# Mamba selective-scan block with layer norms and a SiLU-gated FFN

A Trainium2 kernel in raw Bass, and a series of changes to it. Each change is traced through the code, then its result is given.

The kernel walks rows of 1024 tokens as two 512-token chunks, with a peeled first row, a hardware loop over the middle rows and a peeled last row. Each compute engine runs its own stream of 16 "quads" per chunk. The vector engine scans 64 channel-block and state pairs, the scalar engine makes the decays in PSUM, the Pool engine makes the drive terms, and the tensor engine transposes the states and sums them with C. The side tables `PE_SIDE`, `ACT_SIDE` and `DVE_SIDE` place the next chunk's projections and the previous chunk's output projection and FFN between the scan steps, sharing the banks `bx` and `by`. Only semaphores order the engines: most producers add a fixed number of increments per chunk, and `k.count(per, i)` turns "item i of chunk k" into an absolute value to wait for.

## The inputs

The reference program's inputs, by name, type and shape:

~~~text
L0_attn_x: float32 [8, 1024, 256]
L0_attn_W_in: float32 [1024, 256]
L0_attn_conv_w: float32 [512, 4]
L0_attn_conv_b: float32 [512]
L0_attn_W_xproj: float32 [48, 512]
L0_attn_W_dt: float32 [512, 16]
L0_attn_b_dt: float32 [512]
L0_attn_A_log: float32 [512, 16]
L0_attn_D_skip: float32 [512]
L0_attn_W_out: float32 [256, 512]
L0_ffn_w_gate: int32 [768, 256]
L0_ffn_w_up: int32 [768, 256]
L0_ffn_w_down: int32 [256, 768]
~~~

## The kernel

This version passes the check below.

~~~python
from contextlib import ExitStack
import concourse.bass as bass
from concourse import mybir
P = 128
T = 512
TB = T // P
TS = 32
DM = 256
DI = 512
CB = DI // P
N = 16
R = 16
KW = 4
HD = 768
HB = HD // P
DH = DM // P
EPS = 1e-5
QUADS = CB * N // 4
STEPS = CB * N
EXP_LN_SET = "natural_log_exp_and_others"
ALU = mybir.AluOpType
ACT = mybir.ActivationFunctionType
F32 = mybir.dt.float32
I32 = mybir.dt.int32
PE_SIDE = {
    (0, 0): [("xi", 0)], (0, 1): [("gT", 0)], (0, 2): [("xi", 1)], (0, 3): [("gT", 1)],
    (1, 0): [("xi", 2)], (1, 1): [("gT", 2)], (1, 2): [("xi", 3)], (1, 3): [("gT", 3)],
    (2, 0): [("z", 0)], (2, 1): [("out", 0)], (2, 3): [("z", 1)],
    (3, 0): [("out", 1)], (3, 1): [("z", 2)], (3, 3): [("z", 3)],
    (4, 0): [("out", 2)], (4, 2): [("out", 3)], (5, 1): [("xproj", 0)],
    (5, 3): [("x1T", 0)], (6, 0): [("dt", 0)], (6, 1): [("dt", 1), ("x1T", 1)],
    (6, 2): [("dt", 2)], (6, 3): [("dt", 3)],
    (7, 1): [("gate", 0)], (7, 3): [("up", 0)], (8, 1): [("gate", 1)], (8, 3): [("up", 1)],
    (9, 1): [("gate", 2)], (9, 3): [("up", 2)], (10, 1): [("gate", 3)], (10, 3): [("up", 3)],
    (11, 1): [("gate", 4)], (11, 3): [("up", 4)], (12, 1): [("gate", 5)], (12, 3): [("up", 5)],
    (13, 2): [("down", 0)], (14, 0): [("down", 1)], (14, 2): [("down", 2)], (15, 1): [("down", 3)],
}
ACT_SIDE = {
    (0, 1): [("xi", 0)], (0, 2): [("gT", 0)], (0, 3): [("xi", 1)],
    (1, 0): [("gT", 1)], (1, 1): [("xi", 2)], (1, 2): [("gT", 2)], (1, 3): [("xi", 3)],
    (2, 0): [("gT", 3)], (2, 1): [("z", 0)], (3, 0): [("z", 1)], (3, 2): [("z", 2)],
    (4, 0): [("z", 3)],
    (5, 2): [("xproj", 0)], (6, 0): [("x1T", 0)], (6, 2): [("x1T", 1)],
    (7, 2): [("tanh", 0)], (8, 2): [("tanh", 1)], (9, 2): [("tanh", 2)], (10, 2): [("tanh", 3)],
    (11, 2): [("tanh", 4)], (12, 2): [("tanh", 5)],
    (13, 0): [("log", 0)], (14, 2): [("log", 1)],
}
SILU_QUAD = 4
SILU_ORDER = [
    ("side", 0), ("decay", 0), ("hT", 0), ("decay", 1), ("hT", 1), ("side", 1), ("decay", 2), ("side", 2),
    ("decay", 3), ("side", 3),
    ("u", 0), ("u", 1), ("hT", 2), ("u", 2), ("u", 3), ("hT", 3), ("sz", 0), ("sz", 1), ("hT", 4),
    ("sz", 2), ("sz", 3), ("decay", 4), ("side", 4), ("decay", 5), ("hT", 5), ("side", 5),
    ("decay", 6), ("hT", 6), ("side", 6), ("decay", 7), ("hT", 7), ("side", 7),
]
DVE_SIDE = {
    (0, 0): [("dt_half", 1)], (0, 2): [("conv", 0, 0)], (0, 3): [("conv", 0, 1)],
    (1, 0): [("conv", 1, 0), ("gate_y", 3)],
    (1, 1): [("conv", 1, 1)],
    (1, 2): [("norm2", 0), ("conv", 2, 0)], (1, 3): [("conv", 2, 1)],
    (2, 0): [("conv", 3, 0)], (2, 1): [("conv", 3, 1)], (2, 3): [("r1", 0)],
    (3, 1): [("r1", 1)], (4, 1): [("r1", 2)], (4, 3): [("r1", 3)], (5, 0): [("norm1", 0)],
    (5, 1): [("gate_y", 0)], (6, 1): [("xb", 0)], (6, 2): [("xb", 1)],
    (6, 3): [("xb", 2)], (7, 0): [("xb", 3)], (7, 1): [("min", 0)],
    (7, 3): [("gs", 0)], (8, 1): [("hid", 0)], (8, 3): [("gs", 1)], (9, 1): [("gate_y", 1), ("hid", 1)],
    (9, 3): [("gs", 2)], (10, 1): [("hid", 2)], (10, 3): [("gs", 3)], (11, 1): [("hid", 3)],
    (11, 3): [("gs", 4)], (12, 1): [("hid", 4)], (12, 3): [("gs", 5)], (13, 1): [("hid", 5), ("gate_y", 2)],
    (13, 3): [("dt_half", 0), ("min", 1)],
    (14, 0): [("r2", 0)], (14, 2): [("r2", 1)], (15, 0): [("r2", 2)], (15, 2): [("r2", 3)],
}
class Chunk:
    def __init__(self, row, half):
        self.row, self.half = row, half
    def __add__(self, d):
        return Chunk(self.row, self.half + d)
    @property
    def parity(self):
        return self.half % 2
    def count(self, per, i):
        return self.row * (2 * per) + (self.half * per + i)
    def tokens(self):
        return self.row * (2 * T) + self.half * T
def wait(eng, sem, value):
    if not isinstance(value, int) or value > 0:
        eng.wait_ge(sem, value)
def decay_bank(parity, i):
    return (i + parity) % 3
def decay_before(parity, i):
    if i >= 3:
        return i - 3
    bank = decay_bank(parity, i)
    return max(j for j in range(STEPS) if decay_bank(1 - parity, j) == bank) - STEPS
def mamba_ffn(nc, x, xT, W_inT, conv_w, conv_b, W_xT, W_dtT, b_dt, A_log, D_skip, W_outT,
              w_gT, w_uT, w_dT, out):
    ROWS = x.shape[0] // (2 * T)
    bc_dram = nc.dram_tensor("bc_scratch", [2 * N, T], F32, kind="Internal").ap()
    with ExitStack() as ctx:
        def sb(name, shape, dt=F32):
            return ctx.enter_context(nc.sbuf_tensor(name, shape, dt))
        def pb(name):
            return ctx.enter_context(nc.psum_tensor(name, [P, 512], F32))
        def sem(name):
            return ctx.enter_context(nc.semaphore(name))
        w_in = sb("w_in", [P, DH, 2 * DI])
        w_x = sb("w_x", [P, CB, R + 2 * N])
        w_dt = sb("w_dt", [R, DI])
        w_out = sb("w_out", [P, CB, DM])
        w_g = sb("w_g", [P, DH, HD])
        w_u = sb("w_u", [P, DH, HD])
        w_d = sb("w_d", [P, HB, DM])
        cw = sb("cw", [P, CB, KW])
        cbias = sb("cbias", [P, CB])
        bdt = sb("bdt", [P, CB])
        dsk = sb("dsk", [P, CB])
        a_neg = sb("a_neg", [P, CB, N])
        ident = sb("ident", [P, P])
        diag_d = sb("diag_d", [P, CB, P])
        of_token = sb("of_token", [P, TS])
        half_neg = sb("half_neg", [P, TB])
        eps = sb("eps", [P, TB])
        spare = sb("spare", [P, 1])
        xt = sb("xt", [P, 2, DH, T])
        res = sb("res", [P, TB, DM])
        xi = sb("xi", [P, 2, KW - 1 + T])
        hist = sb("hist", [P, CB, KW - 1])
        acc = sb("acc", [P, CB, T])
        u = sb("u", [P, 2, CB, T])
        dt = sb("dt", [P, CB, T])
        dtu = sb("dtu", [P, CB, T])
        sz = sb("sz", [P, TB, DI])
        b_all = sb("b_all", [P, N, T])
        c_col = sb("c_col", [P, 4, N])
        diag_c = sb("diag_c", [P, 4, N, TS])
        dbl = sb("dbl", [R + 2 * N, T])
        drive = sb("drive", [P, 4, 2, T])
        h = sb("h", [P, 2, T, 4])
        state = sb("state", [P, STEPS])
        hT = sb("hT", [P, 4, T])
        yg = sb("yg", [P, TB, DI])
        hid = sb("hid", [P, HB, T])
        stats = sb("stats", [P, 2, TB, 6])
        mv = sb("mv", [P, 2, TB, 2])
        var = sb("var", [P, 2, TB])
        rstd = sb("rstd", [P, 2, TB])
        decay = [pb(f"decay{i}") for i in range(3)]
        tp = [pb(f"tp{i}") for i in range(2)]
        yb = pb("yb")
        bx = pb("bx")
        by = pb("by")
        l_w = sem("l_w"); l_xt = [sem("l_xt0"), sem("l_xt1")]; l_res = sem("l_res")
        st_bc = sem("st_bc"); l_c = sem("l_c"); l_b = [sem(f"l_b{g}") for g in range(4)]
        st_out = sem("st_out")
        p_t = sem("p_t"); p_y = sem("p_y"); p_xi = sem("p_xi"); p_z = sem("p_z"); p_x = sem("p_x")
        p_dt = sem("p_dt"); p_gT = sem("p_gT"); p_out = sem("p_out"); p_x1T = sem("p_x1T")
        p_gate = sem("p_gate"); p_up = sem("p_up"); p_down = sem("p_down")
        a_da = sem("a_da"); a_ev = sem("a_ev"); a_xi = sem("a_xi"); a_u = sem("a_u"); a_z = sem("a_z")
        a_sz = sem("a_sz"); a_dbl = sem("a_dbl"); a_e = sem("a_e"); a_ln = sem("a_ln")
        a_gT = sem("a_gT"); a_x1T = sem("a_x1T"); a_th = sem("a_th"); a_set = sem("a_set")
        v_h = sem("v_h"); v_st = sem("v_st"); v_yg = sem("v_yg"); v_conv = sem("v_conv")
        v_xb = sem("v_xb"); v_mn = sem("v_mn"); v_dt = sem("v_dt"); v_dtu = sem("v_dtu")
        v_r1 = sem("v_r1"); v_s1 = sem("v_s1"); v_x1 = sem("v_x1"); v_gs = sem("v_gs")
        v_hid = sem("v_hid"); v_r2 = sem("v_r2"); v_s2 = sem("v_s2"); v_o = sem("v_o")
        v_set = sem("v_set")
        g_set = sem("g_set"); g_dr = sem("g_dr"); g_dc = sem("g_dc")
        g_n = [sem("g_n1"), sem("g_n2")]
        loads = [
            (w_in[:, :, :], W_inT.rearrange("(a p) n -> p a n", p=P)),
            (w_x[:, :, :], W_xT.rearrange("(a p) n -> p a n", p=P)),
            (w_dt[:, :], W_dtT),
            (w_out[:, :, :], W_outT.rearrange("(a p) n -> p a n", p=P)),
            (w_g[:, :, :].bitcast(I32), w_gT.rearrange("(a p) n -> p a n", p=P)),
            (w_u[:, :, :].bitcast(I32), w_uT.rearrange("(a p) n -> p a n", p=P)),
            (w_d[:, :, :].bitcast(I32), w_dT.rearrange("(a p) n -> p a n", p=P)),
            (cw[:, :, :], conv_w.rearrange("(a p) n -> p a n", p=P)),
            (cbias[:, :], conv_b),
            (bdt[:, :], b_dt),
            (dsk[:, :], D_skip),
            (a_neg[:, :, :], A_log.rearrange("(a p) n -> p a n", p=P)),
        ]
        ALL_LOADED = 16 * len(loads)
        SETUP_V = 8
        block = ctx.enter_context(nc.Block())
        @block.sync
        def _(eng):
            def load_xt(k):
                eng.dma_start(xt[:, k.parity, :, :],
                              xT[:, bass.ds(k.tokens(), T)].rearrange("(a p) t -> p a t", p=P))\
                   .then_inc(l_xt[k.parity], 16)
            def spread_bc(k):
                wait(eng, a_dbl, k.count(2, 2))
                eng.dma_start(bc_dram, dbl[R:R + 2 * N, :]).then_inc(st_bc, 16)
                wait(eng, st_bc, k.count(16, 16))
                for n in range(N):
                    g, s = n // 4, n % 4
                    eng.dma_start(c_col[s:P - 3 + s:4, g, :], bc_dram[N + n, :].rearrange("(b t) -> t b", t=TS),
                                  allow_slow_non_contiguous=True).then_inc(l_c, 16)
            def load_b(g):
                src = bc_dram[4 * g:4 * g + 4, :].rearrange("(o n) t -> o n t", o=1)
                eng.dma_start(b_all[:, 4 * g:4 * g + 4, :], src.to_broadcast([P, 4, T]))\
                   .then_inc(l_b[g], 16)
            def store(k):
                wait(eng, v_o, k.count(4, 4))
                eng.dma_start(out[bass.ds(k.tokens(), T), :].rearrange("(a p) d -> p a d", p=P),
                              res[:, :, :]).then_inc(st_out, 16)
            def load_res(k):
                wait(eng, st_out, k.count(16, 0))
                eng.dma_start(res[:, :, :],
                              x[bass.ds(k.tokens(), T), :].rearrange("(a p) d -> p a d", p=P))\
                   .then_inc(l_res, 16)
            def chunk(k, tail, head, more, late=True):
                if late:
                    store(k + -2)
                if tail:
                    load_res(k + -1)
                if head:
                    spread_bc(k + 1)
                if more:
                    if tail:
                        wait(eng, p_up, k.count(6, 0))
                    else:
                        wait(eng, p_z, k.count(4, 4))
                    load_xt(k + 2)
                if head:
                    for g in range(4):
                        wait(eng, g_dr, k.count(32, 24 + 2 * g + 2))
                        load_b(g)
            for dst, src in loads:
                eng.dma_start(dst, src).then_inc(l_w, 16)
            load_xt(Chunk(0, 0))
            load_xt(Chunk(0, 1))
            spread_bc(Chunk(0, 0))
            for g in range(4):
                load_b(g)
            for half in range(2):
                chunk(Chunk(0, half), half == 1, True, True, False)
            with eng.Fori(1, ROWS - 1) as row:
                for half in range(2):
                    chunk(Chunk(row, half), True, True, True)
            for half in range(2):
                chunk(Chunk(ROWS - 1, half), True, half == 0, False)
            kl = Chunk(ROWS - 1, 1)
            store(kl + -1)
            load_res(kl)
            store(kl)
            eng.wait_ge(st_out, 2 * ROWS * 16)
        @block.gpsimd
        def _(eng):
            def drive_unit(k, j):
                cb, n = j // 8, 2 * (j % 8)
                wait(eng, v_h, k.count(STEPS, 2 * (j - 4) + 2))
                if cb == 0 and n % 4 == 0:
                    wait(eng, l_b[n // 4], k.count(16, 16))
                if j % 16 == 0:
                    wait(eng, v_dtu, k.count(2, j // 16 + 1))
                src = dtu[:, cb, :].rearrange("p (o t) -> p o t", o=1).to_broadcast([P, 2, T])
                nc.gpsimd.tensor_tensor(drive[:, j % 4, :, :], src, b_all[:, n:n + 2, :],
                                        ALU.mult).then_inc(g_dr, 1)
            def diagonals(k, g):
                if g == 0:
                    wait(eng, l_c, k.count(16 * N, 16 * N))
                wait(eng, p_y, k.count(64, -64 + 4 * (12 + g) + 4))
                mask = of_token[:, :].rearrange("p (o t) -> p o t", o=1).to_broadcast([P, N, TS])
                col = c_col[:, g, :].rearrange("p (b o) -> p b o", o=1).to_broadcast([P, N, TS])
                nc.gpsimd.tensor_tensor(diag_c[:, g, :, :], mask, col, ALU.mult).then_inc(g_dc, 1)
            def inverse_std(k, norm):
                wait(eng, (v_s1, v_s2)[norm], k.count(8, 8))
                nc.gpsimd.tensor_tensor(var[:, norm, :], mv[:, norm, :, 1], eps[:, :], ALU.add)\
                  .then_inc(g_n[norm], 1)
                eng.wait_ge(g_n[norm], k.count(2, 1))
                nc.gpsimd.tensor_tensor(rstd[:, norm, :], var[:, norm, :], half_neg[:, :], ALU.pow)\
                  .then_inc(g_n[norm], 1)
            def chunk(k, tail, head, late=True):
                for q in range(QUADS):
                    drive_unit(k, 2 * q)
                    drive_unit(k, 2 * q + 1)
                    if q == 1 and late:
                        inverse_std(k + -2, 1)
                    if q == 4 and tail:
                        inverse_std(k + -1, 0)
                    if q in (0, 1):
                        diagonals(k, q + 2)
                    if q in (14, 15) and head:
                        diagonals(k + 1, q - 14)
            nc.gpsimd.memset(ident[:, :], 0.0).then_inc(g_set, 1)
            nc.gpsimd.memset(half_neg[:, :], -0.5).then_inc(g_set, 1)
            nc.gpsimd.memset(eps[:, :], EPS).then_inc(g_set, 1)
            nc.gpsimd.memset(of_token[:, :], 1.0).then_inc(g_set, 1)
            eng.wait_ge(g_set, 4)
            nc.gpsimd.affine_select(out=ident[:, :], in_=ident[:, :], compare_op=ALU.not_equal, fill=1.0,
                                    base=0, pattern=[[-1, P]], channel_multiplier=1).then_inc(g_set, 1)
            eng.wait_ge(g_set, 5)
            for base, sign in ((0, 1), (3, -1)):
                nc.gpsimd.affine_select(out=of_token[:, :], in_=of_token[:, :], compare_op=ALU.is_ge,
                                        fill=0.0, base=base, pattern=[[-4 * sign, TS]],
                                        channel_multiplier=sign).then_inc(g_set, 1)
                eng.wait_ge(g_set, 6 if sign > 0 else 7)
            diagonals(Chunk(0, 0), 0)
            diagonals(Chunk(0, 0), 1)
            for half in range(2):
                chunk(Chunk(0, half), half == 1, True, False)
            with eng.Fori(1, ROWS - 1) as row:
                for half in range(2):
                    chunk(Chunk(row, half), True, True)
            for half in range(2):
                chunk(Chunk(ROWS - 1, half), True, half == 0)
            inverse_std(Chunk(ROWS - 1, 0), 1)
            inverse_std(Chunk(ROWS - 1, 1), 0)
            inverse_std(Chunk(ROWS - 1, 1), 1)
        @block.scalar
        def _(eng):
            act = nc.scalar.activation
            def decay_step(k, i):
                cb, n = i // N, i % N
                wait(eng, v_h, k.count(STEPS, decay_before(k.parity, i) + 1))
                if i % 32 == 0:
                    wait(eng, v_dt, k.count(2, i // 32 + 1))
                act(decay[decay_bank(k.parity, i)][:, :], dt[:, cb, :], ACT.Exp,
                    scale=a_neg[:, cb, n:n + 1]).then_inc(a_da, 1)
            def evacuate(k, g):
                wait(eng, p_t, k.count(64, g + 1))
                wait(eng, p_y, k.count(64, g - 3))
                act(hT[:, g % 4, :], tp[g % 2][:, :], ACT.Copy).then_inc(a_ev, 1)
            def copy_xi(k, cb):
                wait(eng, p_xi, k.count(4, cb + 1))
                if cb >= 2:
                    wait(eng, v_conv, k.count(24, 6 * (cb - 1)))
                else:
                    wait(eng, v_dt, k.count(2, 0))
                act(xi[:, cb % 2, KW - 1:], bx[:, :], ACT.Copy).then_inc(a_xi, 1)
            def copy_z(k, tb):
                wait(eng, p_z, k.count(4, tb + 1))
                wait(eng, v_yg, k.count(4, 0))
                act(sz[:, tb, :], bx[:, :], ACT.Copy).then_inc(a_z, 1)
            def silu_u(k, cb):
                wait(eng, v_conv, k.count(24, 6 * (cb + 1)))
                wait(eng, p_y, k.count(64, -64))
                act(u[:, k.parity, cb, :], acc[:, cb, :], ACT.Silu).then_inc(a_u, 1)
            def silu_z(k, tb):
                eng.wait_ge(a_z, k.count(4, tb + 1))
                act(sz[:, tb, :], sz[:, tb, :], ACT.Silu).then_inc(a_sz, 1)
            def copy_dbl(k):
                wait(eng, p_x, k.count(1, 1))
                wait(eng, st_bc, k.count(16, 0))
                for b in range(2):
                    act(dbl[:, b * T // 2:(b + 1) * T // 2], bx[b * P // 2:b * P // 2 + R + 2 * N, 0:T // 2],
                        ACT.Copy).then_inc(a_dbl, 1)
            def softplus_log(k, half):
                tmp = xi[:, :, 0:T]
                wait(eng, v_mn, k.count(2, half + 1))
                act(tmp, tmp, ACT.Exp).then_inc(a_e, 1)
                eng.wait_ge(a_e, k.count(2, half + 1))
                act(tmp, tmp, ACT.Ln, bias=1.0).then_inc(a_ln, 1)
            def copy_gT(k, cb):
                wait(eng, p_gT, k.count(4, cb + 1))
                act(hid[:, cb, :], by[:, :], ACT.Copy).then_inc(a_gT, 1)
            def copy_x1T(k, dh):
                wait(eng, p_x1T, k.count(2, dh + 1))
                act(xt[:, (k.parity + 1) % 2, dh, :], by[:, :], ACT.Copy).then_inc(a_x1T, 1)
            def tanh_gate(k, m):
                wait(eng, p_gate, k.count(6, m + 1))
                act(hid[:, m, :], bx[:, :], ACT.Tanh, scale=0.5).then_inc(a_th, 1)
            def side(k, q, j, tail, head):
                for what, i in ACT_SIDE.get((q, j), []):
                    if what == "xi" and head:
                        copy_xi(k + 1, i)
                    if what == "z":
                        copy_z(k, i)
                    if what == "xproj" and head:
                        copy_dbl(k + 1)
                    if what == "log" and head:
                        if i == 0:
                            nc.scalar.preload_act_table_set(EXP_LN_SET)
                        softplus_log(k + 1, i)
                    if what == "gT" and tail:
                        copy_gT(k + -1, i)
                    if what == "x1T" and tail:
                        copy_x1T(k + -1, i)
                    if what == "tanh" and tail:
                        tanh_gate(k + -1, i)
            def decays(k, q, j, head):
                i = 4 * q + 2 + j
                if i < STEPS:
                    decay_step(k, i)
                elif head:
                    decay_step(k + 1, i - STEPS)
            def evacuations(k, q, j, first):
                if q >= 1:
                    evacuate(k, 4 * (q - 1) + j)
                elif not first:
                    evacuate(k + -1, 60 + j)
            def silu_quads(k, q, tail, head):
                for step in SILU_ORDER:
                    what, i = step
                    if what == "decay":
                        decays(k, q + i // 4, i % 4, head)
                    if what == "hT":
                        evacuations(k, q + i // 4, i % 4, False)
                    if what == "side":
                        side(k, q + i // 4, i % 4, tail, head)
                    if what == "u" and head:
                        silu_u(k + 1, i)
                    if what == "sz":
                        silu_z(k, i)
            def chunk(k, tail, head, first=False):
                q = 0
                while q < QUADS:
                    if q == SILU_QUAD:
                        silu_quads(k, q, tail, head)
                        q += 2
                        continue
                    for j in range(4):
                        decays(k, q, j, head)
                        evacuations(k, q, j, first)
                        side(k, q, j, tail, head)
                    q += 1
            eng.wait_ge(l_w, ALL_LOADED)
            act(a_neg[:, :, :], a_neg[:, :, :], ACT.Exp).then_inc(a_set, 1)
            k0 = Chunk(0, 0)
            for cb in range(CB):
                copy_xi(k0, cb)
            for cb in range(CB):
                silu_u(k0, cb)
            copy_dbl(k0)
            nc.scalar.preload_act_table_set(EXP_LN_SET)
            for half in range(2):
                softplus_log(k0, half)
            eng.wait_ge(v_set, SETUP_V)
            decay_step(k0, 0)
            decay_step(k0, 1)
            for half in range(2):
                chunk(Chunk(0, half), half == 1, True, half == 0)
            with eng.Fori(1, ROWS - 1) as row:
                for half in range(2):
                    chunk(Chunk(row, half), True, True)
            for half in range(2):
                chunk(Chunk(ROWS - 1, half), True, half == 0)
            kl = Chunk(ROWS - 1, 1)
            for g in range(60, 64):
                evacuate(kl, g)
            for cb in range(CB):
                copy_gT(kl, cb)
            for dh in range(DH):
                copy_x1T(kl, dh)
            for m in range(HB):
                tanh_gate(kl, m)
        @block.vector
        def _(eng):
            tt, ts, stt = nc.vector.tensor_tensor, nc.vector.tensor_scalar, nc.vector.scalar_tensor_tensor
            def scan(k, i):
                q = i // 4
                wait(eng, a_da, k.count(STEPS, i + 1))
                if i % 2 == 0:
                    wait(eng, g_dr, k.count(32, i // 2 + 1))
                if i % 4 == 0:
                    wait(eng, p_t, k.count(64, 4 * (q - 1)))
                start = 0.0
                if k.parity:
                    start = state[:, i:i + 1]
                    if i == 0:
                        eng.wait_ge(v_st, k.count(QUADS // 2, QUADS // 2))
                elif i % 4 == 0 and q >= 2:
                    eng.wait_ge(v_st, k.count(QUADS // 2, q - 1))
                nc.vector.tensor_tensor_scan(h[:, q % 2, :, i % 4], decay[decay_bank(k.parity, i)][:, :],
                                             drive[:, (i // 2) % 4, i % 2, :], start, ALU.mult, ALU.add)\
                  .then_inc(v_h, 1)
            def save_state(k, q):
                eng.wait_ge(v_h, k.count(STEPS, 4 * q + 4))
                nc.vector.tensor_copy(state[:, 4 * q:4 * q + 4], h[:, q % 2, T - 1, :]).then_inc(v_st, 1)
            def gate_y(k, cb):
                wait(eng, p_y, k.count(64, 16 * (cb + 1)))
                if cb == 0:
                    wait(eng, a_sz, k.count(4, 4))
                    wait(eng, p_gT, k.count(4, 0))
                cols = slice(cb * P, (cb + 1) * P)
                tt(yg[:, :, cols], yb[:, :].rearrange("p (a c) -> p a c", c=P), sz[:, :, cols], ALU.mult)\
                    .then_inc(v_yg, 1)
            def conv(k, cb, part):
                s = cb % 2
                done = 6 * cb
                if part == 0:
                    wait(eng, v_conv, k.count(24, done))
                    wait(eng, v_dtu, k.count(2, 0))
                    if k.parity:
                        nc.vector.tensor_copy(xi[:, s, 0:KW - 1], hist[:, cb, :]).then_inc(v_conv, 1)
                    else:
                        nc.vector.memset(xi[:, s, 0:KW - 1], 0.0).then_inc(v_conv, 1)
                    wait(eng, a_xi, k.count(4, cb + 1))
                    wait(eng, a_u, k.count(4, 0))
                    eng.wait_ge(v_conv, k.count(24, done + 1))
                    nc.vector.tensor_copy(hist[:, cb, :], xi[:, s, T:T + KW - 1])\
                      .then_inc(v_conv, 1)
                    ts(acc[:, cb, :], xi[:, s, 3:3 + T], cw[:, cb, 3:4], cbias[:, cb:cb + 1],
                       ALU.mult, ALU.add).then_inc(v_conv, 1)
                    taps = (2,)
                else:
                    taps = (1, 0)
                for tap in taps:
                    eng.wait_ge(v_conv, k.count(24, done + 5 - tap))
                    stt(acc[:, cb, :], xi[:, s, tap:tap + T], cw[:, cb, tap:tap + 1], acc[:, cb, :],
                        ALU.mult, ALU.add).then_inc(v_conv, 1)
            def add_bias(k, cb):
                wait(eng, p_dt, k.count(4, cb + 1))
                if cb == 0:
                    wait(eng, a_u, k.count(4, 4))
                ts(acc[:, cb, :], bx[:, :], bdt[:, cb:cb + 1], None, ALU.add).then_inc(v_xb, 1)
            def clamp(k, half):
                eng.wait_ge(v_xb, k.count(4, 2 * half + 2))
                if half == 1:
                    eng.wait_ge(v_dt, k.count(2, 1))
                else:
                    eng.wait_ge(v_conv, k.count(24, 24))
                ts(xi[:, :, 0:T], acc[:, 2 * half:2 * half + 2, :], 40.0, None, ALU.min).then_inc(v_mn, 1)
            def dt_half(k, half):
                two = slice(2 * half, 2 * half + 2)
                wait(eng, a_ln, k.count(2, half + 1))
                wait(eng, a_da, k.count(STEPS, -STEPS + 32 * (half + 1)))
                tt(dt[:, two, :], acc[:, two, :], xi[:, :, 0:T], ALU.max).then_inc(v_dt, 1)
                eng.wait_ge(v_dt, k.count(2, half + 1))
                wait(eng, a_u, k.count(4, 4))
                wait(eng, g_dr, k.count(32, -32 + 16 * (half + 1)))
                tt(dtu[:, two, :], dt[:, two, :], u[:, k.parity, two, :], ALU.mult).then_inc(v_dtu, 1)
            def add_and_stats(k, tb, norm, ready, bank, done, stat):
                wait(eng, ready, k.count(4, tb + 1))
                if norm == 0 and tb == 0:
                    wait(eng, l_res, k.count(16, 16))
                tt(res[:, tb, :], bank[:, 0:DM], res[:, tb, :], ALU.add).then_inc(done, 1)
                eng.wait_ge(done, k.count(4, tb + 1))
                nc.vector.bn_stats(stats[:, norm, tb, :], res[:, tb, :]).then_inc(stat, 1)
                eng.wait_ge(stat, k.count(8, 2 * tb + 1))
                nc.vector.memset(spare[:, :], 0.0)
                nc.vector.bn_aggr(mv[:, norm, tb, :], stats[:, norm, tb, :]).then_inc(stat, 1)
            def normalise(k, norm, done):
                wait(eng, g_n[norm], k.count(2, 2))
                for tb in range(TB):
                    ts(res[:, tb, :], res[:, tb, :], mv[:, norm, tb, 0:1], rstd[:, norm, tb:tb + 1],
                       ALU.subtract, ALU.mult).then_inc(done, 1)
            def gate_silu(k, m):
                wait(eng, a_th, k.count(6, m + 1))
                stt(hid[:, m, :], hid[:, m, :], 1.0, bx[:, :], ALU.add, ALU.mult).then_inc(v_gs, 1)
            def hidden(k, m):
                wait(eng, p_up, k.count(6, m + 1))
                eng.wait_ge(v_gs, k.count(6, m + 1))
                tt(hid[:, m, :], by[:, :], hid[:, m, :], ALU.mult).then_inc(v_hid, 1)
            def side(k, q, j, tail, head, first, late):
                for what, i, *part in DVE_SIDE.get((q, j), []):
                    if what == "dt_half":
                        if i == 1:
                            dt_half(k, 1)
                        elif head:
                            dt_half(k + 1, 0)
                    if what == "conv" and head:
                        conv(k + 1, i, part[0])
                    if what == "gate_y":
                        if i < 3:
                            gate_y(k, i)
                        elif not first:
                            gate_y(k + -1, 3)
                    if what == "xb" and head:
                        add_bias(k + 1, i)
                    if what == "min" and head:
                        clamp(k + 1, i)
                    if what == "r1" and tail:
                        add_and_stats(k + -1, i, 0, p_out, by, v_r1, v_s1)
                    if what == "norm1" and tail:
                        normalise(k + -1, 0, v_x1)
                    if what == "gs" and tail:
                        gate_silu(k + -1, i)
                    if what == "hid" and tail:
                        hidden(k + -1, i)
                    if what == "r2" and tail:
                        add_and_stats(k + -1, i, 1, p_down, (by, bx)[i % 2], v_r2, v_s2)
                    if what == "norm2" and late:
                        normalise(k + -2, 1, v_o)
            def chunk(k, tail, head, first=False, late=True):
                for q in range(QUADS):
                    for j in range(4):
                        scan(k, 4 * q + j)
                        side(k, q, j, tail, head, first, late)
                    if not k.parity:
                        save_state(k, q)
            eng.wait_ge(l_w, ALL_LOADED)
            for w, s in ((w_g, 1.0 / 127.0), (w_u, 1.0 / 127.0)):
                ts(w[:, :, :], w[:, :, :].bitcast(I32), s, None, ALU.mult).then_inc(v_set, 1)
            ts(w_d[:, :, :], w_d[:, :, :].bitcast(I32), 1.0 / 127.0, 0.5, ALU.mult, ALU.mult)\
                .then_inc(v_set, 1)
            eng.wait_ge(g_set, 5)
            for cb in range(CB):
                ts(diag_d[:, cb, :], ident[:, :], dsk[:, cb:cb + 1], None, ALU.mult).then_inc(v_set, 1)
            eng.wait_ge(a_set, 1)
            ts(a_neg[:, :, :], a_neg[:, :, :], -1.0, None, ALU.mult).then_inc(v_set, 1)
            k0 = Chunk(0, 0)
            for cb in range(CB):
                conv(k0, cb, 0)
                conv(k0, cb, 1)
            for cb in range(CB):
                add_bias(k0, cb)
            clamp(k0, 0)
            dt_half(k0, 0)
            clamp(k0, 1)
            for half in range(2):
                chunk(Chunk(0, half), half == 1, True, half == 0, False)
            with eng.Fori(1, ROWS - 1) as row:
                for half in range(2):
                    chunk(Chunk(row, half), True, True)
            for half in range(2):
                chunk(Chunk(ROWS - 1, half), True, half == 0)
            kl = Chunk(ROWS - 1, 1)
            normalise(kl + -1, 1, v_o)
            gate_y(kl, 3)
            for tb in range(TB):
                add_and_stats(kl, tb, 0, p_out, by, v_r1, v_s1)
            normalise(kl, 0, v_x1)
            for m in range(HB):
                gate_silu(kl, m)
                hidden(kl, m)
            for tb in range(TB):
                add_and_stats(kl, tb, 1, p_down, (by, bx)[tb % 2], v_r2, v_s2)
            normalise(kl, 1, v_o)
        @block.tensor
        def _(eng):
            mm = nc.tensor.matmul
            def transposes(k, g):
                q, f = g // 4, g % 4
                if f == 0:
                    wait(eng, v_h, k.count(STEPS, 4 * q + 4))
                wait(eng, a_ev, k.count(64, g - 1))
                for b in range(4):
                    t0 = (4 * f + b) * TS
                    last = nc.tensor.transpose(tp[g % 2][:, b * P:(b + 1) * P],
                                               h[:, q % 2, t0:t0 + TS, :].rearrange("p t s -> p (t s)"), ident[:, :])
                last.then_inc(p_t, 1)
            def skip_term(k, cb):
                wait(eng, v_yg, k.count(4, cb))
                wait(eng, a_u, k.count(4, 4))
                for tb in range(TB):
                    mm(yb[:, tb * P:(tb + 1) * P], u[:, k.parity, cb, tb * P:(tb + 1) * P],
                       diag_d[:, cb, :], start=tb == 0, stop=False, skip_group_check=True)
            def sum_states(k, g):
                q, f = g // 4, g % 4
                if g % 16 == 0:
                    skip_term(k, g // 16)
                if g < 16 and f == 0:
                    wait(eng, g_dc, k.count(4, q + 1))
                wait(eng, a_ev, k.count(64, g + 1))
                for b in range(4):
                    last = mm(yb[b * TS:(b + 1) * TS, f * P:(f + 1) * P], diag_c[:, q % 4, 4 * f + b, :],
                              hT[:, g % 4, b * P:(b + 1) * P], start=False, stop=q % 4 == 3,
                              skip_group_check=True)
                last.then_inc(p_y, 1)
            def product(bank, pairs, done):
                for i, (lhsT, rhs) in enumerate(pairs):
                    last = mm(bank, lhsT, rhs, start=i == 0, stop=i == len(pairs) - 1)
                last.then_inc(done, 1)
            def in_xi(k, cb, tail_before):
                if cb == 0:
                    wait(eng, l_xt[k.parity], k.row * 16 + (k.half // 2 + 1) * 16)
                    if tail_before:
                        wait(eng, v_r2, k.count(4, -8))
                    else:
                        wait(eng, v_xb, k.count(4, 0))
                else:
                    wait(eng, a_xi, k.count(4, cb))
                product(bx[:, :], [(w_in[:, d, cb * P:(cb + 1) * P], xt[:, k.parity, d, :])
                                   for d in range(DH)], p_xi)
            def in_z(k, tb, head):
                if tb == 0 and head:
                    wait(eng, a_xi, k.count(4, 8))
                if tb == 0 and not head:
                    wait(eng, v_r2, k.count(4, -4))
                if tb > 0:
                    wait(eng, a_z, k.count(4, tb))
                product(bx[:, :], [(xt[:, k.parity, d, tb * P:(tb + 1) * P], w_in[:, d, DI:2 * DI])
                                   for d in range(DH)], p_z)
            def x_proj(k, z_before):
                wait(eng, a_z, z_before)
                wait(eng, a_xi, k.count(4, 4))
                wait(eng, a_u, k.count(4, 4))
                for c in range(CB):
                    for b in range(2):
                        last = mm(bx[b * P // 2:b * P // 2 + R + 2 * N, 0:T // 2], w_x[:, c, :],
                                  u[:, k.parity, c, b * T // 2:(b + 1) * T // 2],
                                  start=c == 0, stop=c == CB - 1)
                last.then_inc(p_x, 1)
            def dt_proj(k, cb):
                if cb == 0:
                    wait(eng, a_dbl, k.count(2, 2))
                else:
                    wait(eng, v_xb, k.count(4, cb))
                product(bx[:, :], [(w_dt[:, cb * P:(cb + 1) * P], dbl[0:R, :])], p_dt)
            def turn_gated(k, cb):
                wait(eng, v_yg, k.count(4, cb + 1))
                if cb == 0:
                    wait(eng, v_r2, k.count(4, -1))
                else:
                    wait(eng, a_gT, k.count(4, cb))
                for tb in range(TB):
                    last = nc.tensor.transpose(by[:, tb * P:(tb + 1) * P],
                                               yg[:, tb, cb * P:(cb + 1) * P], ident[:, :])
                last.then_inc(p_gT, 1)
            def out_proj(k, tb):
                if tb == 0:
                    wait(eng, a_gT, k.count(4, 4))
                else:
                    wait(eng, v_r1, k.count(4, tb))
                product(by[:, 0:DM], [(hid[:, c, tb * P:(tb + 1) * P], w_out[:, c, :])
                                      for c in range(CB)], p_out)
            def turn_x1(k, dh):
                if dh == 0:
                    wait(eng, v_x1, k.count(4, 4))
                else:
                    wait(eng, a_x1T, k.count(2, 1))
                for tb in range(TB):
                    last = nc.tensor.transpose(by[:, tb * P:(tb + 1) * P],
                                               res[:, tb, dh * P:(dh + 1) * P], ident[:, :])
                last.then_inc(p_x1T, 1)
            def gate_up(k, m, weight, bank, done):
                x1 = xt[:, (k.parity + 1) % 2, :, :]
                product(bank[:, :], [(weight[:, d, m * P:(m + 1) * P], x1[:, d, :])
                                     for d in range(DH)], done)
            def gate(k, m, before):
                if m == 0:
                    wait(eng, a_x1T, k.count(2, 2))
                    wait(eng, *before)
                else:
                    wait(eng, v_gs, k.count(6, m))
                gate_up(k, m, w_g, bx, p_gate)
            def up(k, m):
                if m == 0:
                    wait(eng, a_x1T, k.count(2, 2))
                else:
                    wait(eng, v_hid, k.count(6, m))
                gate_up(k, m, w_u, by, p_up)
            def down(k, tb):
                if tb < 2:
                    wait(eng, v_hid, k.count(6, 6))
                else:
                    wait(eng, v_r2, k.count(4, tb - 1))
                product((by, bx)[tb % 2][:, 0:DM], [(hid[:, m, tb * P:(tb + 1) * P], w_d[:, m, :])
                                                    for m in range(HB)], p_down)
            def side(k, q, j, tail, head, tail_before):
                for what, i in PE_SIDE.get((q, j), []):
                    if what == "xi" and head:
                        in_xi(k + 1, i, tail_before)
                    if what == "z":
                        in_z(k, i, head)
                    if what == "xproj" and head:
                        x_proj(k + 1, k.count(4, 4))
                    if what == "dt" and head:
                        dt_proj(k + 1, i)
                    if what == "gT" and tail:
                        turn_gated(k + -1, i)
                    if what == "out" and tail:
                        out_proj(k + -1, i)
                    if what == "x1T" and tail:
                        turn_x1(k + -1, i)
                    if what == "gate" and tail:
                        gate(k + -1, i, (v_xb, (k + 1).count(4, 4)) if head else (a_z, k.count(4, 4)))
                    if what == "up" and tail:
                        up(k + -1, i)
                    if what == "down" and tail:
                        down(k + -1, i)
            def chunk(k, tail, head, first=False, second=False):
                for q in range(QUADS):
                    for j in range(4):
                        g = 4 * (q - 1) + j
                        if g >= 0:
                            transposes(k, g)
                        elif not first:
                            transposes(k + -1, 64 + g)
                        side(k, q, j, tail, head, not (first or second))
                        if g >= 1:
                            sum_states(k, g - 1)
                        elif not first:
                            sum_states(k + -1, 63 + g)
            eng.wait_ge(l_w, ALL_LOADED)
            eng.wait_ge(g_set, 5)
            eng.wait_ge(v_set, SETUP_V)
            k0 = Chunk(0, 0)
            for cb in range(CB):
                in_xi(k0, cb, False)
            x_proj(k0, 0)
            for cb in range(CB):
                dt_proj(k0, cb)
            for half in range(2):
                chunk(Chunk(0, half), half == 1, True, half == 0, half == 1)
            with eng.Fori(1, ROWS - 1) as row:
                for half in range(2):
                    chunk(Chunk(row, half), True, True)
            for half in range(2):
                chunk(Chunk(ROWS - 1, half), True, half == 0)
            kl = Chunk(ROWS - 1, 1)
            for g in range(60, 64):
                transposes(kl, g)
                sum_states(kl, g - 1)
            sum_states(kl, 63)
            for cb in range(CB):
                turn_gated(kl, cb)
            for tb in range(TB):
                out_proj(kl, tb)
            for dh in range(DH):
                turn_x1(kl, dh)
            for m in range(HB):
                gate(kl, m, (v_r2, kl.count(4, 0)))
                up(kl, m)
            for tb in range(TB):
                down(kl, tb)
def kernel(L0_attn_x, L0_attn_W_in, L0_attn_conv_w, L0_attn_conv_b, L0_attn_W_xproj, L0_attn_W_dt,
           L0_attn_b_dt, L0_attn_A_log, L0_attn_D_skip, L0_attn_W_out, L0_ffn_w_gate, L0_ffn_w_up,
           L0_ffn_w_down):
    import numpy as np
    import concourse.bacc as bacc
    from concourse.bass_utils import run_bass_kernel_spmd
    def columns(v):
        return np.asarray(v).reshape(-1, P).T
    x = np.ascontiguousarray(L0_attn_x).reshape(-1, DM)
    arrays = {
        "x": x, "xT": x.T, "W_inT": L0_attn_W_in.T, "conv_w": L0_attn_conv_w, "conv_b": columns(L0_attn_conv_b),
        "W_xT": L0_attn_W_xproj.T, "W_dtT": L0_attn_W_dt.T, "b_dt": columns(L0_attn_b_dt), "A_log": L0_attn_A_log,
        "D_skip": columns(L0_attn_D_skip), "W_outT": L0_attn_W_out.T, "w_gT": L0_ffn_w_gate.T,
        "w_uT": L0_ffn_w_up.T, "w_dT": L0_ffn_w_down.T,
    }
    arrays = {f"in_{k}": np.ascontiguousarray(v) for k, v in arrays.items()}
    nc = bacc.Bacc("TRN2", target_bir_lowering=False, num_devices=1)
    args = [nc.dram_tensor(k, v.shape, mybir.dt.from_np(v.dtype), kind="ExternalInput").ap()
            for k, v in arrays.items()]
    out = nc.dram_tensor("out", x.shape, F32, kind="ExternalOutput").ap()
    mamba_ffn(nc, *args, out)
    got = run_bass_kernel_spmd(nc, [arrays], core_ids=[0]).results[0]["out"]
    return got.reshape(L0_attn_x.shape)
~~~

## The check

Each version is built for the chip and then run in the instruction-level simulator with its race detector on. The run must end, and the outputs must be finite and agree with the reference within bounds. A version can fail by a data race (a PSUM bank conflict among them), a semaphore race, a deadlock, NaN or inf, wrong values, a read of memory that it has not written, or a refusal by the build. The simulator fills memory that was never written with NaN and refuses most reads of bytes that still belong to an earlier tile.

## Change 1, to the kernel above

~~~diff
--- before.py
+++ after.py
@@ -187,7 +187,7 @@
                               xT[:, bass.ds(k.tokens(), T)].rearrange("(a p) t -> p a t", p=P))\
                    .then_inc(l_xt[k.parity], 16)
             def spread_bc(k):
-                wait(eng, a_dbl, k.count(2, 2))
+                wait(eng, a_dbl, k.count(1, 1))
                 eng.dma_start(bc_dram, dbl[R:R + 2 * N, :]).then_inc(st_bc, 16)
                 wait(eng, st_bc, k.count(16, 16))
                 for n in range(N):
~~~

The change lowers the `a_dbl` value that `spread_bc` waits for from two per chunk to one per chunk, and leaves `copy_dbl` as it was. Two things are to be checked: whether both `copy_dbl` halves of that chunk are in `dbl` before the DMA to `bc_dram` reads it, and whether the previous chunk's `load_b` and `c_col` reads of `bc_dram` are complete before that DMA overwrites it.

`copy_dbl` issues two activations per chunk, each with `.then_inc(a_dbl, 1)`. The first writes columns 0 to 255 of the 48 rows of `dbl`, the second columns 256 to 511. The DMA in `spread_bc` reads `dbl[R:R + 2 * N, :]`, which is rows 16 to 47 over all 512 columns. For `Chunk(0, 0)`, `k.count(1, 1)` is 1, so the wait opens on the first copy alone. In front of it the sync stream holds twelve weight loads and two `load_xt` transfers. The DMA's read of columns 256 to 511 is therefore unordered with the second copy's write: a data race on `dbl` in the first chunk.

For `bc_dram`, chunk 0 has no earlier reader. In chunk 1 the wait is for 2, which chunk 0's own two copies supply. The `c_col` and `load_b` reads then stand ahead of the overwrite only in issue order, and the Trainium skill (DMA: Bandwidth & Descriptors) says nothing orders DMAs across the 16 engines. That is a second fault; the race on `dbl` comes a chunk earlier and is met first.

Verdict: it fails with a data race.

Result: the version failed with a data race.

~~~text
RaceCondition: Single-core race (core 0)
READ(dbl) without proper synchronization with prior op WRITE(dbl) which is Activation instruction #11, but this READ is only synchronized with Activation instructions through #10. The current op is SDMA packets on HWDGE queue of SP (qSPDynamicHW) engines 0,1,2,3,4,5,6,7,8,9,10,11,12,13,14,15 (#14 on engine 0).
Prior Instruction I-1049 : ACT Activation out=[dt.float32@dbl_set+256:[[512, 48], [1, 256]]] in=[dt.float32@bx_set+32768:[[512, 48], [1, 256]], 0, 1, 0] func=ActivationFunctionType.Copy  update:S[a_dbl]++1
Current Instruction I-67 :  SP DMACopy wait:S[a_dbl]>=1 out=[dt.float32@bc_scratch_set:[[512, 32], [1, 512]]] in=[dt.float32@dbl_set+8192:[[512, 32], [1, 512]]] queue=qSPDynamicHW mode=Copy oob_is_err=True cce_op=AluOpType.bypass single_packet=False ant_dge_precooked=True  update:S[st_bc]+=16
~~~

## Change 2, to the kernel above

~~~diff
--- before.py
+++ after.py
@@ -187,7 +187,7 @@
                               xT[:, bass.ds(k.tokens(), T)].rearrange("(a p) t -> p a t", p=P))\
                    .then_inc(l_xt[k.parity], 16)
             def spread_bc(k):
-                wait(eng, a_dbl, k.count(2, 2))
+                wait(eng, a_dbl, k.count(1, 1))
                 eng.dma_start(bc_dram, dbl[R:R + 2 * N, :]).then_inc(st_bc, 16)
                 wait(eng, st_bc, k.count(16, 16))
                 for n in range(N):
@@ -341,9 +341,7 @@
             def copy_dbl(k):
                 wait(eng, p_x, k.count(1, 1))
                 wait(eng, st_bc, k.count(16, 0))
-                for b in range(2):
-                    act(dbl[:, b * T // 2:(b + 1) * T // 2], bx[b * P // 2:b * P // 2 + R + 2 * N, 0:T // 2],
-                        ACT.Copy).then_inc(a_dbl, 1)
+                act(dbl[:, :], bx[0:R + 2 * N, :], ACT.Copy).then_inc(a_dbl, 1)
             def softplus_log(k, half):
                 tmp = xi[:, :, 0:T]
                 wait(eng, v_mn, k.count(2, half + 1))
@@ -675,15 +673,10 @@
                 wait(eng, a_z, z_before)
                 wait(eng, a_xi, k.count(4, 4))
                 wait(eng, a_u, k.count(4, 4))
-                for c in range(CB):
-                    for b in range(2):
-                        last = mm(bx[b * P // 2:b * P // 2 + R + 2 * N, 0:T // 2], w_x[:, c, :],
-                                  u[:, k.parity, c, b * T // 2:(b + 1) * T // 2],
-                                  start=c == 0, stop=c == CB - 1)
-                last.then_inc(p_x, 1)
+                product(bx[0:R + 2 * N, :], [(w_x[:, c, :], u[:, k.parity, c, :]) for c in range(CB)], p_x)
             def dt_proj(k, cb):
                 if cb == 0:
-                    wait(eng, a_dbl, k.count(2, 2))
+                    wait(eng, a_dbl, k.count(1, 1))
                 else:
                     wait(eng, v_xb, k.count(4, cb))
                 product(bx[:, :], [(w_dt[:, cb * P:(cb + 1) * P], dbl[0:R, :])], p_dt)
~~~

The change makes `x_proj` one full-width product into `bx[0:R + 2 * N, :]`, makes `copy_dbl` one copy, and sets the `a_dbl` waits to one per chunk. Two things are to be checked: whether every wait on `a_dbl` matches the increments `copy_dbl` now makes, and whether the rows and columns `x_proj` writes in `bx` are those `copy_dbl` reads.

`copy_dbl` now holds one `act` with `.then_inc(a_dbl, 1)`, so after chunk c, counted from 0, `a_dbl` stands at c + 1. Two lines wait on it: the one in `spread_bc` and the `cb == 0` branch of `dt_proj`. Both use `k.count(1, 1)`, which is `row * 2 + half + 1`, also c + 1. Each opens on this chunk's copy, and that single copy fills all 48 rows and 512 columns of `dbl`.

`product` issues four matmuls, one per `c`. `w_x[:, c, :]` is 128 by 48 and `u[:, k.parity, c, :]` is 128 by 512, so they write partitions 0 to 47 and columns 0 to 511 of `bx`. That is 512 fp32, the one bank per matmul that the Trainium skill allows (PSUM — Partial Sum Buffer). Only the first has `start`, and the last increments `p_x`, for which `copy_dbl` waits before it reads the same `bx[0:R + 2 * N, :]`. The next writer of `bx`, `dt_proj` with `cb` 0, waits for `a_dbl` and so follows that read.

Verdict: it passes the check.

Result: the version passed the check.

## Change 3, to the kernel above

~~~diff
--- before.py
+++ after.py
@@ -501,7 +501,7 @@
             def add_bias(k, cb):
                 wait(eng, p_dt, k.count(4, cb + 1))
                 if cb == 0:
-                    wait(eng, a_u, k.count(4, 4))
+                    wait(eng, a_u, k.count(1, 1))
                 ts(acc[:, cb, :], bx[:, :], bdt[:, cb:cb + 1], None, ALU.add).then_inc(v_xb, 1)
             def clamp(k, half):
                 eng.wait_ge(v_xb, k.count(4, 2 * half + 2))
@@ -516,7 +516,7 @@
                 wait(eng, a_da, k.count(STEPS, -STEPS + 32 * (half + 1)))
                 tt(dt[:, two, :], acc[:, two, :], xi[:, :, 0:T], ALU.max).then_inc(v_dt, 1)
                 eng.wait_ge(v_dt, k.count(2, half + 1))
-                wait(eng, a_u, k.count(4, 4))
+                wait(eng, a_u, k.count(1, 1))
                 wait(eng, g_dr, k.count(32, -32 + 16 * (half + 1)))
                 tt(dtu[:, two, :], dt[:, two, :], u[:, k.parity, two, :], ALU.mult).then_inc(v_dtu, 1)
             def add_and_stats(k, tb, norm, ready, bank, done, stat):
~~~

The change lowers the `a_u` waits in `add_bias` and `dt_half` from four per chunk to one per chunk, while `silu_u` still increments four times. Two things are to be checked: whether every `silu_u` read of `acc` is ordered before `add_bias` overwrites that block, and whether all of the chunk's `u` blocks are written before `dt_half` multiplies them into `dtu`.

`silu_u` reads `acc[:, cb, :]` and increments `a_u` four times per chunk; `add_bias` overwrites those blocks. Its first line waits for `p_dt` at `k.count(4, cb + 1)`. That increment comes from `dt_proj`, whose `cb == 0` call waits for `a_dbl` at `k.count(2, 2)`. `copy_dbl` gives that after waiting for `p_x`, and `x_proj` gives `p_x` after `wait(eng, a_u, k.count(4, 4))`, which stands unchanged. So for chunk c, `a_u` has reached 4(c + 1) before even the first `add_bias` runs. All four reads of `acc` are over, and the lowered wait for c + 1 is already met.

`dt_half` is on the same vector stream, behind that chunk's `add_bias`. The prologue calls `add_bias` four times before `dt_half(k0, 0)`. In `DVE_SIDE`, `("xb", 0)` to `("xb", 3)` fill slots (6, 1) to (7, 0), `("dt_half", 0)` follows at (13, 3), and `("dt_half", 1)` at (0, 0) of the next body. The stream has passed the `p_dt` wait by then, so every `u` block is written before the multiply into `dtu`.

Verdict: it passes the check.

Result: the version passed the check.

## Change 4, to the kernel above

~~~diff
--- before.py
+++ after.py
@@ -485,7 +485,7 @@
                     else:
                         nc.vector.memset(xi[:, s, 0:KW - 1], 0.0).then_inc(v_conv, 1)
                     wait(eng, a_xi, k.count(4, cb + 1))
-                    wait(eng, a_u, k.count(4, 0))
+                    wait(eng, a_u, k.count(1, 0))
                     eng.wait_ge(v_conv, k.count(24, done + 1))
                     nc.vector.tensor_copy(hist[:, cb, :], xi[:, s, T:T + KW - 1])\
                       .then_inc(v_conv, 1)
~~~

The change lowers the `a_u` value that `conv` waits for, before it writes `hist` and `acc`, from four to one per earlier chunk. Two things are to be checked: whether the earlier chunk's `silu_u` reads of `acc` are ordered before `conv` rewrites it, and whether the earlier chunk's `add_bias`, with its own `a_u` wait, precedes that `conv` in the vector engine's order throughout.

For chunk c, counted from 0, the wait in `conv` falls from 4c to c; in chunk 0 both are 0 and `wait` emits nothing. The readers at stake are chunk c - 1's four `silu_u`, the last of which raises `a_u` to 4c. `add_bias` for chunk c - 1 runs on the same vector stream and, at `cb == 0`, has `wait(eng, a_u, k.count(4, 4))`, which is 4c for that chunk. The stream cannot pass that line until those reads are done. `conv` also waits for `v_dtu` at `k.count(2, 0)`, so chunk c - 1's `dt_half` reads of `acc` are complete too.

The prologue runs `conv(k0, ...)`, then the four `add_bias(k0, cb)`, then the first `chunk`. In every body with `head` true, `conv(k + 1)` fills slots (0, 2) to (2, 1) and `add_bias(k + 1)` slots (6, 1) to (7, 0). So `add_bias(k)` was issued one body earlier, or in the prologue, before `conv(k + 1)`. This holds from the first row through the loop into the last row, whose second half has `head` false and runs no `conv`.

Verdict: it passes the check.

Result: the version passed the check.

## Change 5, on top of change 2

~~~diff
--- before.py
+++ after.py
@@ -629,7 +629,7 @@
                 last.then_inc(p_t, 1)
             def skip_term(k, cb):
                 wait(eng, v_yg, k.count(4, cb))
-                wait(eng, a_u, k.count(4, 4))
+                wait(eng, a_u, k.count(1, 1))
                 for tb in range(TB):
                     mm(yb[:, tb * P:(tb + 1) * P], u[:, k.parity, cb, tb * P:(tb + 1) * P],
                        diag_d[:, cb, :], start=tb == 0, stop=False, skip_group_check=True)
@@ -672,7 +672,7 @@
             def x_proj(k, z_before):
                 wait(eng, a_z, z_before)
                 wait(eng, a_xi, k.count(4, 4))
-                wait(eng, a_u, k.count(4, 4))
+                wait(eng, a_u, k.count(1, 1))
                 product(bx[0:R + 2 * N, :], [(w_x[:, c, :], u[:, k.parity, c, :]) for c in range(CB)], p_x)
             def dt_proj(k, cb):
                 if cb == 0:
~~~

The change lowers the `a_u` waits in `skip_term` and `x_proj` from four per chunk to one per chunk, and leaves the increments in `silu_u` as they were. Two things are to be checked: whether all four `u` blocks of the chunk are written before the `x_proj` product reads them, and whether the `u` block that `skip_term` reads is written before its matmuls.

In the scalar prologue the four `copy_xi` come after the `Exp` of `a_neg`, then `silu_u(k0, 0)` to `silu_u(k0, 3)`, each writing one block of `u` and adding 1 to `a_u`. On the tensor engine `x_proj(k0, 0)` skips the `a_z` wait, since `z_before` is 0. It then waits for `a_xi` at 4, which the copies supply, and for `a_u` at `k.count(1, 1)`, which is 1. `product` then issues matmuls for `c` 0 to 3. The one for `c` 0 reads block 0, which the wait covers. The one for `c` 1 reads `u[:, 0, 1, :]`, whose writer signals `a_u` 2. That read is unordered with the write of `silu_u(k0, 1)`: a data race on `u`, and blocks 2 and 3 are exposed alike.

`skip_term(k, 0)` follows `transposes(k, 0)`, which waits for `v_h`. The scan behind it waits for `g_dr`, the drive for `v_dtu`, and `dt_half` for `a_u` at `k.count(4, 4)`. All blocks are written by then, so that place holds. The race is in `x_proj`, in the prologue.

Verdict: it fails with a data race.

Result: the version failed with a data race.

~~~text
RaceCondition: Single-core race (core 0)
READ(u) without proper synchronization with prior op WRITE(u) which is Activation instruction #7, but this READ is only synchronized with Activation instructions through #6.
Prior Instruction I-1042 : ACT Activation wait:S[v_conv]>=12 out=[dt.float32@u_set+512:[[4096, 128], [1, 512]]] in=[dt.float32@acc_set+512:[[2048, 128], [1, 512]], 0, 1, 0] func=ActivationFunctionType.Silu  update:S[a_u]++1
Current Instruction I-6758 :  PE Matmult out=[dt.float32@bx_set:[[512, 48], [1, 512]]] in=[dt.float32@u_set+512:[[4096, 128], [1, 512]], dt.float32@w_x_set+48:[[192, 128], [1, 48]]] start_tensor_calc=False stop_tensor_calc=False tile_size=(128, 64) tile_position=(0, 0) 
~~~
